# Earlier start of two output projections on the tensor engine, and the constant loads moved to the scalar engine's DMA queue

A Trainium2 kernel in raw Bass, reviewed for correctness before it was run.

## The reference

~~~python
import numpy as np
import jax
import jax.numpy as jnp
def _softmax(x, axis=-1):
    return jax.nn.softmax(x, axis=axis)
def _gelu(x):
    return jax.nn.gelu(x, approximate=True)
def _silu(x):
    return jax.nn.silu(x)
def _sigmoid(x):
    return jax.nn.sigmoid(x)
def _layernorm(x, axis=-1, eps=1e-05):
    m = jnp.mean(x, axis=axis, keepdims=True)
    v = jnp.var(x, axis=axis, keepdims=True)
    return (x - m) / jnp.sqrt(v + eps)
def _scatter_add(tgt, idx, src, axis=0):
    return tgt.at[idx].add(src)
def _segment_sum(src, seg, n):
    return jax.ops.segment_sum(src, seg, n)
kernel_name = 'mk_xattn_seq_d2_seqx_r2_cbe095'
def setup_inputs(seed: int=0):
    np.random.seed(seed)
    _w = jnp.asarray
    def _rec_inputs():
        import jax
        import jax.numpy as jnp
        _rk = jax.random.key(seed)
        x = -0.0005207 + 1.001 * jax.random.normal(jax.random.fold_in(_rk, 1), (4, 1024, 512), jnp.float32)
        _lenS = 1024 - jax.random.randint(jax.random.fold_in(_rk, 7), (4,), 0, max(1, 1024 // 4) + 1, jnp.int32)
        _lenS2 = 64 - jax.random.randint(jax.random.fold_in(_rk, 8), (4,), 0, max(1, 64 // 4) + 1, jnp.int32)
        _ctx_1024P = jax.random.normal(jax.random.fold_in(_rk, 11), (4, 16, 512), jnp.float32)
        _ctx_1024c = jax.random.dirichlet(jax.random.fold_in(_rk, 511), 0.3 * jnp.ones((16,), jnp.float32), (4, 64))
        _ctx_1024t = jnp.einsum('bsk,bkd->bsd', _ctx_1024c, _ctx_1024P)
        _ctx_1024t = _ctx_1024t * jax.lax.rsqrt(jnp.mean(jnp.square(_ctx_1024t)) + 1e-12) * 0.953939
        ctx_1024 = -0.000514642 + 1.00011 * (_ctx_1024t + 0.3 * jax.random.normal(jax.random.fold_in(_rk, 611), (4, 64, 512), jnp.float32))
        fside_Bx16xSxS2_0 = -1.47943e-05 + 1.00017 * jax.random.normal(jax.random.fold_in(_rk, 12), (4, 16, 1024, 64), jnp.float32)
        return (x, ctx_1024, fside_Bx16xSxS2_0)
    x, ctx_1024, fside_Bx16xSxS2_0 = _rec_inputs()
    def _L0_xattn_setup():
        import jax, jax.numpy as jnp
        import numpy as np
        N_HEADS = 16
        D_MODEL = 512
        D_K = 64
        D_V = 64
        LN_EPS = 1e-06
        key = jax.random.key(seed)
        ks = jax.random.split(key, 16)
        B, L, D = (4, 256, D_MODEL)
        s = 1.0 / np.sqrt(D)
        return {'q': jax.random.normal(ks[0], (B, L, D), jnp.float32), 'k': jax.random.normal(ks[1], (B, L, D), jnp.float32), 'v': jax.random.normal(ks[2], (B, L, D), jnp.float32), 'bias': jax.random.normal(ks[3], (B, N_HEADS, L, L), jnp.float32), 'graph_attn_bias': jax.random.normal(ks[4], (B, N_HEADS, L, L), jnp.float32), 'wq': jax.random.normal(ks[5], (D, N_HEADS * D_K), jnp.float32) * s, 'bq': jnp.zeros((N_HEADS * D_K,), jnp.float32), 'wk': jax.random.normal(ks[6], (D, N_HEADS * D_K), jnp.float32) * s, 'bk': jnp.zeros((N_HEADS * D_K,), jnp.float32), 'wv': jax.random.normal(ks[7], (D, N_HEADS * D_V), jnp.float32) * s, 'bv': jnp.zeros((N_HEADS * D_V,), jnp.float32), 'wo': jax.random.normal(ks[8], (N_HEADS * D_V, D), jnp.float32) * s, 'bo': jnp.zeros((D,), jnp.float32), 'ln_g': jnp.ones((D,), jnp.float32), 'ln_b': jnp.zeros((D,), jnp.float32)}
    _L0_xattn_all = _L0_xattn_setup()
    _L0_xattn_in = {k: v for k, v in _L0_xattn_all.items() if k in ('wq', 'bq', 'wk', 'bk', 'wv', 'bv', 'wo', 'bo', 'ln_g', 'ln_b')}
    del _L0_xattn_all
    def _L1_xattn_setup():
        import jax, jax.numpy as jnp
        import numpy as np
        B, N, M, D, H = (2, 1024, 77, 512, 16)
        DH = D // H
        SCALE = DH ** (-0.5)
        EPS = 1e-05
        def _round_ste(x):
            return x + jax.lax.stop_gradient(jnp.round(x) - x)
        def _fq(x, delta, zp, n_bits):
            xi = _round_ste(x / delta) + zp
            xq = jnp.clip(xi, 0.0, 2.0 ** n_bits - 1.0)
            return (xq - zp) * delta
        def _ln(x, g, b):
            mu = jnp.mean(x, -1, keepdims=True)
            var = jnp.var(x, -1, keepdims=True)
            return (x - mu) * jax.lax.rsqrt(var + EPS) * g + b
        def _attn(x, ctx, wq, wk, wv, wo, bo, dq, dk, dv, dw):
            b, n, _ = x.shape
            m = ctx.shape[1]
            q = (x @ wq).reshape(b, n, H, DH).transpose(0, 2, 1, 3)
            k = (ctx @ wk).reshape(b, m, H, DH).transpose(0, 2, 1, 3)
            v = (ctx @ wv).reshape(b, m, H, DH).transpose(0, 2, 1, 3)
            sim = jnp.einsum('bhid,bhjd->bhij', _fq(q, dq, 128.0, 8), _fq(k, dk, 128.0, 8)) * SCALE
            attn = jax.nn.softmax(sim, axis=-1)
            out = jnp.einsum('bhij,bhjd->bhid', _fq(attn, dw, 0.0, 8), _fq(v, dv, 128.0, 8))
            out = out.transpose(0, 2, 1, 3).reshape(b, n, D)
            return out @ wo + bo
        key = jax.random.key(seed)
        ks = jax.random.split(key, 16)
        w = lambda k, s: jax.random.normal(k, s, jnp.float32) * 0.02
        d = lambda v: jnp.full((1,), v, jnp.float32)
        return {'x': jax.random.normal(ks[0], (B, N, D), jnp.float32), 'context': jax.random.normal(ks[1], (B, M, D), jnp.float32), 'ln1_g': jnp.ones((D,), jnp.float32), 'ln1_b': jnp.zeros((D,), jnp.float32), 'ln2_g': jnp.ones((D,), jnp.float32), 'ln2_b': jnp.zeros((D,), jnp.float32), 'ln3_g': jnp.ones((D,), jnp.float32), 'ln3_b': jnp.zeros((D,), jnp.float32), 'a1_wq': w(ks[2], (D, D)), 'a1_wk': w(ks[3], (D, D)), 'a1_wv': w(ks[4], (D, D)), 'a1_wo': w(ks[5], (D, D)), 'a1_bo': jnp.zeros((D,), jnp.float32), 'a2_wq': w(ks[6], (D, D)), 'a2_wk': w(ks[7], (D, D)), 'a2_wv': w(ks[8], (D, D)), 'a2_wo': w(ks[9], (D, D)), 'a2_bo': jnp.zeros((D,), jnp.float32), 'ff_w1': w(ks[10], (D, 8 * D)), 'ff_b1': jnp.zeros((8 * D,), jnp.float32), 'ff_w2': w(ks[11], (4 * D, D)), 'ff_b2': jnp.zeros((D,), jnp.float32), 'd_q1': d(0.02), 'd_k1': d(0.02), 'd_v1': d(0.02), 'd_w1': d(1.0 / 255.0), 'd_q2': d(0.02), 'd_k2': d(0.02), 'd_v2': d(0.02), 'd_w2': d(1.0 / 255.0)}
    _L1_xattn_all = _L1_xattn_setup()
    _L1_xattn_in = {k: v for k, v in _L1_xattn_all.items() if k in ('ln1_g', 'ln1_b', 'ln2_g', 'ln2_b', 'ln3_g', 'ln3_b', 'a1_wq', 'a1_wk', 'a1_wv', 'a1_wo', 'a1_bo', 'a2_wq', 'a2_wk', 'a2_wv', 'a2_wo', 'a2_bo', 'ff_w1', 'ff_b1', 'ff_w2', 'ff_b2', 'd_q1', 'd_k1', 'd_v1', 'd_w1', 'd_q2', 'd_k2', 'd_v2', 'd_w2')}
    del _L1_xattn_all
    return {'x': x, 'ctx_1024': ctx_1024, 'fside_Bx16xSxS2_0': fside_Bx16xSxS2_0, 'L0_xattn_wq': _L0_xattn_in['wq'], 'L0_xattn_bq': _L0_xattn_in['bq'], 'L0_xattn_wk': _L0_xattn_in['wk'], 'L0_xattn_bk': _L0_xattn_in['bk'], 'L0_xattn_wv': _L0_xattn_in['wv'], 'L0_xattn_bv': _L0_xattn_in['bv'], 'L0_xattn_wo': _L0_xattn_in['wo'], 'L0_xattn_bo': _L0_xattn_in['bo'], 'L0_xattn_ln_g': _L0_xattn_in['ln_g'], 'L0_xattn_ln_b': _L0_xattn_in['ln_b'], 'L1_xattn_ln1_g': _L1_xattn_in['ln1_g'], 'L1_xattn_ln1_b': _L1_xattn_in['ln1_b'], 'L1_xattn_ln2_g': _L1_xattn_in['ln2_g'], 'L1_xattn_ln2_b': _L1_xattn_in['ln2_b'], 'L1_xattn_ln3_g': _L1_xattn_in['ln3_g'], 'L1_xattn_ln3_b': _L1_xattn_in['ln3_b'], 'L1_xattn_a1_wq': _L1_xattn_in['a1_wq'], 'L1_xattn_a1_wk': _L1_xattn_in['a1_wk'], 'L1_xattn_a1_wv': _L1_xattn_in['a1_wv'], 'L1_xattn_a1_wo': _L1_xattn_in['a1_wo'], 'L1_xattn_a1_bo': _L1_xattn_in['a1_bo'], 'L1_xattn_a2_wq': _L1_xattn_in['a2_wq'], 'L1_xattn_a2_wk': _L1_xattn_in['a2_wk'], 'L1_xattn_a2_wv': _L1_xattn_in['a2_wv'], 'L1_xattn_a2_wo': _L1_xattn_in['a2_wo'], 'L1_xattn_a2_bo': _L1_xattn_in['a2_bo'], 'L1_xattn_ff_w1': _L1_xattn_in['ff_w1'], 'L1_xattn_ff_b1': _L1_xattn_in['ff_b1'], 'L1_xattn_ff_w2': _L1_xattn_in['ff_w2'], 'L1_xattn_ff_b2': _L1_xattn_in['ff_b2'], 'L1_xattn_d_q1': _L1_xattn_in['d_q1'], 'L1_xattn_d_k1': _L1_xattn_in['d_k1'], 'L1_xattn_d_v1': _L1_xattn_in['d_v1'], 'L1_xattn_d_w1': _L1_xattn_in['d_w1'], 'L1_xattn_d_q2': _L1_xattn_in['d_q2'], 'L1_xattn_d_k2': _L1_xattn_in['d_k2'], 'L1_xattn_d_v2': _L1_xattn_in['d_v2'], 'L1_xattn_d_w2': _L1_xattn_in['d_w2']}
def reference(x, ctx_1024, fside_Bx16xSxS2_0, L0_xattn_wq, L0_xattn_bq, L0_xattn_wk, L0_xattn_bk, L0_xattn_wv, L0_xattn_bv, L0_xattn_wo, L0_xattn_bo, L0_xattn_ln_g, L0_xattn_ln_b, L1_xattn_ln1_g, L1_xattn_ln1_b, L1_xattn_ln2_g, L1_xattn_ln2_b, L1_xattn_ln3_g, L1_xattn_ln3_b, L1_xattn_a1_wq, L1_xattn_a1_wk, L1_xattn_a1_wv, L1_xattn_a1_wo, L1_xattn_a1_bo, L1_xattn_a2_wq, L1_xattn_a2_wk, L1_xattn_a2_wv, L1_xattn_a2_wo, L1_xattn_a2_bo, L1_xattn_ff_w1, L1_xattn_ff_b1, L1_xattn_ff_w2, L1_xattn_ff_b2, L1_xattn_d_q1, L1_xattn_d_k1, L1_xattn_d_v1, L1_xattn_d_w1, L1_xattn_d_q2, L1_xattn_d_k2, L1_xattn_d_v2, L1_xattn_d_w2):
    import jax
    import jax.numpy as jnp
    def _L0_xattn_ref(q, k, v, bias, graph_attn_bias, wq, bq, wk, bk, wv, bv, wo, bo, ln_g, ln_b):
        import jax, jax.numpy as jnp
        import numpy as np
        N_HEADS = 16
        D_MODEL = 512
        D_K = 64
        D_V = 64
        LN_EPS = 1e-06
        B, Lq, D = q.shape
        H, dk, dv = (N_HEADS, D_K, D_V)
        residual = q
        qh = (q @ wq + bq).reshape(B, Lq, H, dk).transpose(0, 2, 1, 3)
        kh = (k @ wk + bk).reshape(B, k.shape[1], H, dk).transpose(0, 2, 1, 3)
        vh = (v @ wv + bv).reshape(B, v.shape[1], H, dv).transpose(0, 2, 1, 3)
        scores = jnp.einsum('bhqd,bhkd->bhqk', qh / np.sqrt(dk).astype(qh.dtype), kh)
        scores = scores + bias + graph_attn_bias
        weights = jax.nn.softmax(scores, axis=-1)
        ctx = jnp.einsum('bhqk,bhkd->bhqd', weights, vh)
        ctx = ctx.transpose(0, 2, 1, 3).reshape(B, Lq, H * dv)
        out = ctx @ wo + bo + residual
        mu = jnp.mean(out, axis=-1, keepdims=True)
        var = jnp.var(out, axis=-1, keepdims=True)
        out = (out - mu) * jax.lax.rsqrt(var + LN_EPS) * ln_g + ln_b
        return out
    def _L1_xattn_ref(x, context, ln1_g, ln1_b, ln2_g, ln2_b, ln3_g, ln3_b, a1_wq, a1_wk, a1_wv, a1_wo, a1_bo, a2_wq, a2_wk, a2_wv, a2_wo, a2_bo, ff_w1, ff_b1, ff_w2, ff_b2, d_q1, d_k1, d_v1, d_w1, d_q2, d_k2, d_v2, d_w2):
        import jax, jax.numpy as jnp
        import numpy as np
        B, N, M, D, H = (2, 1024, 77, 512, 16)
        DH = D // H
        SCALE = DH ** (-0.5)
        EPS = 1e-05
        def _round_ste(x):
            return x + jax.lax.stop_gradient(jnp.round(x) - x)
        def _fq(x, delta, zp, n_bits):
            xi = _round_ste(x / delta) + zp
            xq = jnp.clip(xi, 0.0, 2.0 ** n_bits - 1.0)
            return (xq - zp) * delta
        def _ln(x, g, b):
            mu = jnp.mean(x, -1, keepdims=True)
            var = jnp.var(x, -1, keepdims=True)
            return (x - mu) * jax.lax.rsqrt(var + EPS) * g + b
        def _attn(x, ctx, wq, wk, wv, wo, bo, dq, dk, dv, dw):
            b, n, _ = x.shape
            m = ctx.shape[1]
            q = (x @ wq).reshape(b, n, H, DH).transpose(0, 2, 1, 3)
            k = (ctx @ wk).reshape(b, m, H, DH).transpose(0, 2, 1, 3)
            v = (ctx @ wv).reshape(b, m, H, DH).transpose(0, 2, 1, 3)
            sim = jnp.einsum('bhid,bhjd->bhij', _fq(q, dq, 128.0, 8), _fq(k, dk, 128.0, 8)) * SCALE
            attn = jax.nn.softmax(sim, axis=-1)
            out = jnp.einsum('bhij,bhjd->bhid', _fq(attn, dw, 0.0, 8), _fq(v, dv, 128.0, 8))
            out = out.transpose(0, 2, 1, 3).reshape(b, n, D)
            return out @ wo + bo
        h1 = _ln(x, ln1_g, ln1_b)
        x = _attn(h1, h1, a1_wq, a1_wk, a1_wv, a1_wo, a1_bo, d_q1, d_k1, d_v1, d_w1) + x
        h2 = _ln(x, ln2_g, ln2_b)
        x = _attn(h2, context, a2_wq, a2_wk, a2_wv, a2_wo, a2_bo, d_q2, d_k2, d_v2, d_w2) + x
        h3 = _ln(x, ln3_g, ln3_b)
        hg = h3 @ ff_w1 + ff_b1
        a, g = jnp.split(hg, 2, axis=-1)
        x = a * jax.nn.gelu(g, approximate=False) @ ff_w2 + ff_b2 + x
        return x
    x = _L0_xattn_ref(x, ctx_1024, ctx_1024, fside_Bx16xSxS2_0, fside_Bx16xSxS2_0, L0_xattn_wq, L0_xattn_bq, L0_xattn_wk, L0_xattn_bk, L0_xattn_wv, L0_xattn_bv, L0_xattn_wo, L0_xattn_bo, L0_xattn_ln_g, L0_xattn_ln_b)
    x = _L1_xattn_ref(x, ctx_1024, L1_xattn_ln1_g, L1_xattn_ln1_b, L1_xattn_ln2_g, L1_xattn_ln2_b, L1_xattn_ln3_g, L1_xattn_ln3_b, L1_xattn_a1_wq, L1_xattn_a1_wk, L1_xattn_a1_wv, L1_xattn_a1_wo, L1_xattn_a1_bo, L1_xattn_a2_wq, L1_xattn_a2_wk, L1_xattn_a2_wv, L1_xattn_a2_wo, L1_xattn_a2_bo, L1_xattn_ff_w1, L1_xattn_ff_b1, L1_xattn_ff_w2, L1_xattn_ff_b2, L1_xattn_d_q1, L1_xattn_d_k1, L1_xattn_d_v1, L1_xattn_d_w1, L1_xattn_d_q2, L1_xattn_d_k2, L1_xattn_d_v2, L1_xattn_d_w2)
    return x
_drawn_inputs = setup_inputs
def setup_inputs(seed=0):
    import zlib
    import numpy as np
    out = dict(_drawn_inputs(seed))
    spreads = {'L0_xattn_bq': (0.0, 0.1),
     'L0_xattn_bk': (0.0, 2.0),
     'L0_xattn_bv': (0.0, 0.1),
     'L0_xattn_bo': (0.0, 0.1),
     'L0_xattn_ln_g': (1.0, 0.2),
     'L0_xattn_ln_b': (0.0, 0.1),
     'L1_xattn_ln1_g': (1.0, 0.6),
     'L1_xattn_ln1_b': (0.0, 0.8),
     'L1_xattn_ln2_g': (1.0, 0.6),
     'L1_xattn_ln2_b': (0.0, 2.0),
     'L1_xattn_ln3_g': (1.0, 0.6),
     'L1_xattn_ln3_b': (0.0, 2.0),
     'L1_xattn_a1_bo': (0.0, 0.476),
     'L1_xattn_a2_bo': (0.0, 0.509),
     'L1_xattn_ff_b1': (0.0, 0.8),
     'L1_xattn_ff_b2': (0.0, 0.476)}
    factors = {'L1_xattn_a1_wq': 8.0,
     'L1_xattn_a1_wk': 8.0,
     'L1_xattn_a1_wv': 8.0,
     'L1_xattn_a1_wo': 8.0,
     'L1_xattn_a2_wq': 17.911,
     'L1_xattn_a2_wk': 6.815}
    for name, (base, spread) in spreads.items():
        noise = np.random.default_rng([zlib.crc32(name.encode()), seed]).standard_normal(out[name].shape)
        drawn = base * np.exp(spread * noise) if base else spread * noise
        out[name] = jnp.asarray(drawn.astype(out[name].dtype))
    for name, factor in factors.items():
        out[name] = (out[name] * factor).astype(out[name].dtype)
    return out
~~~

## The kernel before

This version passed the check below.

Parts that the change does not touch are left out, as marked.

~~~python
from contextlib import ExitStack
import concourse.bass as bass
from concourse import mybir
F32 = mybir.dt.float32
F32R = mybir.dt.float32r
BF16 = mybir.dt.bfloat16
FP16 = mybir.dt.float16
ALU = mybir.AluOpType
ACT = mybir.ActivationFunctionType
AX = mybir.AxisListType.X
P = 128
B, S, D = 4, 1024, 512
SC = 64
H = 16
DK0, DH = 64, 32
CH = 512
NC = S // CH
NT = CH // P
KT = D // P
PAIRS = H // 2
HG = H // 4
FF = 2048
FT = FF // P
KEYT = S // P
UNITS = HG * NT * 4
ROUND = 12582912.0
HALF = 1024.0
EPS0, EPS1 = 1e-6, 1e-5
Q_LOW, Q_HIGH = -128.0, 127.0
W_HIGH = 255.0
RAW, SPLIT = 2, 2
# ... lines 32 to 45 left out
BLOCKS = weight_blocks()
NBLK = len(BLOCKS)
A_BLK = 7
C_BLK = (NBLK - 6 - NC * A_BLK) // NC
FIRST_A = [6 + A_BLK * c for c in range(NC)]
LO_BY_DVE = (1, 2, 3, 4, 5, 6)
HI_BY_ACT = LO_BY_DVE + tuple(n + 4 for n in FIRST_A)
DOWN = (7, 10, 13, 14)
FIRST_C = [6 + NC * A_BLK + C_BLK * c for c in range(NC)]
# ... lines 55 to 86 left out
FILL, FILLS = bank_fills()
def tmp_order():
    order = []
    for c in range(NC):
        order += [("q0", c, m) for m in range(PAIRS)] + [("h1T", c, k) for k in range(KT)]
    for c in range(NC):
        for kind in ("a1", "h2T", "a2", "h3T"):
            order += [(kind, c, k) for k in range(4)]
    return {key: n for n, key in enumerate(order)}
TMP = tmp_order()
def norm_order():
    order = []
    for c in range(NC):
        for t in range(NT):
            order += [(2 * c, t), (2 * c + 1, t)]
    order += [(j, t) for j in range(2 * NC, 4 * NC) for t in range(NT)]
    return {key: n for n, key in enumerate(order)}
NORM = norm_order()
def block_ends():
    ends = [("k0", 0), ("k0", 1), ("v0", 0), ("v0", 1), ("k2",), ("v2",)]
    partial = 0
    for c in range(NC):
        ends += [("q0", c, 3), ("q0", c, 7), ("o0", c, NT - 1), ("o0", c, NT - 1),
                 ("q1", c, HG - 1), ("k1", c, HG - 1), ("v1", c, NT - 1)]
    for c in range(NC):
        ends += [("o1", c, NT - 1), ("q2", c, HG - 1), ("o2", c, NT - 1)]
        up = [("a", c, 2 * i + 1) for i in range(FF // 256)]
        down = [("partial", partial + j) for j in range(3)] + [("f2", c, NT - 1)]
        partial += 3
        ends += up[0:4] + down[0:1] + up[4:6] + down[1:2] + up[6:8] + down[2:4]
    return ends, partial
BLOCK_END, PARTIALS = block_ends()
ORDER = {key: n for n, key in enumerate(FILL)}
N_CONST = 7 + 9 + 8
class Signal:
    def __init__(self, sem, per_batch, credit=0):
        self.sem, self.per_batch, self.credit = sem, per_batch, credit
    def at(self, b, k):
        assert k + self.credit >= 1
        return b * self.per_batch + (k + self.credit)
def build(nc, a, out):
    ctx = ExitStack()
    with ctx:
        def sb(name, shape, dt=F32):
            return ctx.enter_context(nc.sbuf_tensor(name, shape, dt))
        def sem(name):
            return ctx.enter_context(nc.semaphore(name))
        def signal(name, per_batch, credit=0):
            return Signal(sem(name), per_batch, credit)
        w_raw = [sb(f"w_raw{i}", [P, 4, 512]) for i in range(RAW)]
        w_hi = [sb(f"w_hi{i}", [P, 4, 512], F32R) for i in range(SPLIT)]
        w_lo = [sb(f"w_lo{i}", [P, 4, 512], F32R) for i in range(SPLIT)]
        x = sb("x", [P, NC * NT, D])
        q1 = sb("q1", [P, HG, S], BF16)
        k1 = sb("k1", [P, HG, S], BF16)
        v1 = sb("v1", [P, KEYT, D], BF16)
        ht_hi = sb("ht_hi", [P, KT, CH], F32R)
        ht_lo = sb("ht_lo", [P, KT, CH], F32R)
        tmp = [sb(f"tmp{i}", [P, CH]) for i in range(2)]
        k0_hi = sb("k0_hi", [P, PAIRS, P], F32R)
# ... lines 147 to 150 left out
        v2 = sb("v2", [P, PAIRS, 2 * DH], BF16)
        rows = {n: sb(f"row_{n}", [P, a[n].shape[0]]) for n in
                ("L0_xattn_bv", "L0_xattn_bo", "L0_xattn_ln_g", "L0_xattn_ln_b", "L1_xattn_a1_bo",
                 "L1_xattn_a2_bo", "L1_xattn_ff_b2")}
        cols = {n: sb(f"col_{n}", [P, a[n].shape[0] // P]) for n in
                ("L0_xattn_bq", "L0_xattn_bk", "L1_xattn_ln1_g", "L1_xattn_ln1_b", "L1_xattn_ln2_g",
                 "L1_xattn_ln2_b", "L1_xattn_ln3_g", "L1_xattn_ln3_b", "L1_xattn_ff_b1")}
# ... lines 158 to 180 left out
        def scope(items):
            with ExitStack() as s:
                return [s.enter_context(nc.sbuf_tensor(n, sh, dt)) for n, sh, dt in items]
# ... lines 184 to 192 left out
        NE, NH = 8, 4
# ... lines 194 to 207 left out
        psum = ctx.enter_context(nc.psum_tensor("psum", [P, 8, 512], F32))
# ... lines 209 to 256 left out
        def wait_block_split(eng, b, n):
            if n in LO_BY_DVE:
                eng.wait_ge(w_split_dve.sem, w_split_dve.at(b, LO_BY_DVE.index(n) + 1))
            else:
                eng.wait_ge(w_split.sem, w_split.at(b, before(LO_BY_DVE, n + 1)))
        def wait_block_used(eng, b, n):
            kind, *rest = BLOCK_END[n]
            back = 0 if n >= 0 else 1
            if kind == "partial":
                eng.wait_ge(partial.sem, partial.at(b, rest[0] + 1 - back * PARTIALS))
            else:
                i, m = FILL[BLOCK_END[n]]
                eng.wait_ge(filled[i].sem, filled[i].at(b, m + 1 - back * FILLS[i]))
        def wait_split(eng, b, key):
            eng.wait_ge(tmp_used.sem, tmp_used.at(b, TMP[key] + 1))
        def halves(row, c1, c2, w):
            src = a[w][row:row + 512]
            return [src[:, c1:c1 + 256].rearrange("(k p) n -> p k n", p=P),
                    src[:, c2:c2 + 256].rearrange("(k p) n -> p k n", p=P)]
        W_NAMES = {"q0": "L0_xattn_wq", "k0": "L0_xattn_wk", "v0": "L0_xattn_wv", "o0": "L0_xattn_wo",
                   "q1": "L1_xattn_a1_wq", "k1": "L1_xattn_a1_wk", "v1": "L1_xattn_a1_wv", "o1": "L1_xattn_a1_wo",
                   "q2": "L1_xattn_a2_wq", "k2": "L1_xattn_a2_wk", "v2": "L1_xattn_a2_wv", "o2": "L1_xattn_a2_wo",
                   "f1": "L1_xattn_ff_w1", "f2": "L1_xattn_ff_w2"}
        block = ctx.enter_context(nc.Block())
        @block.sync
        def _(sp):
            n_const = 0
            for n, t in rows.items():
                sp.dma_start(t[:], a[n].partition_broadcast(P)).then_inc(consts_loaded, 16)
                n_const += 1
            for n, t in cols.items():
                sp.dma_start(t[:], a[n].rearrange("(m p) -> p m", p=P), allow_slow_non_contiguous=True).then_inc(consts_loaded, 16)
                n_const += 1
            for i, n in enumerate(deltas):
                sp.dma_start(delta[:, i:i + 1], a[n].partition_broadcast(P)).then_inc(consts_loaded, 16)
                n_const += 1
            assert n_const == N_CONST
            with sp.Fori(0, B) as b:
                def load_block(n):
                    wait_block_split(sp, b, n - RAW)
                    name, row, c1, c2 = BLOCKS[n]
                    for i, src in enumerate(halves(row, c1, c2, W_NAMES[name])):
                        sp.dma_start(w_raw[n % RAW][:, :, 256 * i:256 * i + 256], src).then_inc(raw_loaded[n % RAW].sem, 16)
                def load_bias(c, m):
                    n = c * PAIRS + m
                    if n >= 2:
                        wait_emptied(sp, b, ("s0", (n - 2) // PAIRS, (n - 2) % PAIRS))
                    for h in range(2):
                        src = a["fside"][bass.ds(b, 1), 2 * m + h, c * CH:(c + 1) * CH, :]
                        sp.dma_start(fbias[n % 2][:, :, h, :], src.rearrange("o (t p) s -> p (o t) s", p=P)
                                     ).then_inc(f_loaded[n % 2].sem, 16)
                def load_x(c):
                    sp.wait_ge(out_stored[c].sem, out_stored[c].at(b, 0))
                    sp.dma_start(x[:, c * NT:(c + 1) * NT, :],
                                 a["x"][bass.ds(b, 1), c * CH:(c + 1) * CH, :].rearrange("o (t p) d -> p (o t) d", p=P)
                                 ).then_inc(x_loaded[c].sem, 16)
                load_block(0)
                load_block(1)
                wait_block_used(sp, b, -2)
                sp.dma_start(ctx_sb[:], a["ctx"][bass.ds(b, 1)].rearrange("o s d -> (o s) d")).then_inc(ctx_loaded.sem, 16)
                load_x(0)
                for n in range(2, 6):
# ... lines 319 to 337 left out
            for c in range(NC):
                sp.wait_ge(out_stored[c].sem, 16 + 16 * B)
        @block.gpsimd
        def _(pool):
# ... lines 342 to 347 left out
            with pool.Fori(0, B) as b:
# ... lines 349 to 385 left out
                for c in range(NC):
                    n0 = FIRST_A[c]
                    if n0 not in LO_BY_DVE:
                        split(n0)
                    wait_filled(pool, b, ("xT", c, KT - 1))
                    add_bias(c, "L0_xattn_bo")
                    split(n0 + 1)
# ... lines 393 to 411 left out
                for c in range(NC):
                    n = FIRST_C[c]
                    split(n)
                    for u in range(UNITS):
                        if u == 8:
                            split(n + 1)
# ... lines 418 to 428 left out
                        pool.sem_inc(waits_over, 1)
                        e = e2[t % 2][:]
                        r = rr[t % 2][:].rearrange("p (h o) -> p h o", o=1).broadcast_to((P, H, SC))
                        pool.tensor_tensor(e, e, r, ALU.mult).then_inc(scaled2.sem, 1)
                        pool.wait_ge(scaled2.sem, scaled2.at(b, c * NT + t + 1))
                        if t >= 2:
                            wait_filled(pool, b, ("p2T", c, t - 2))
                        pool.sem_inc(waits_over, 1)
                        pool.tensor_scalar(w2[t % 2][:], e.rearrange("p h s -> p (h s)"), 1.0, HALF, ALU.mult, ALU.add
                                           ).then_inc(w2_ready.sem, 1)
                    split_hi(n + 3)
                    for t in range(NT):
                        split_lo(n + 3, slice(t, t + 1))
                        rsqrt(2 * NC + 2 * c + 1, t)
                    split(n + 4)
                    wait_normalised(NC + 2 * c + 2)
                    add_bias(c, "L1_xattn_ff_b2")
                    for i in range(5, C_BLK):
                        split(n + i)
        @block.scalar
        def _(act):
            act.wait_ge(consts_ready, 1)
            act.sem_inc(out_stored[0].sem, 16)
            act.sem_inc(out_stored[1].sem, 16)
            with act.Fori(0, B) as b:
                def to_tmp(key, hi, view=lambda v: v, **kw):
                    n = TMP[key]
                    wait_filled(act, b, key)
                    act.wait_ge(tmp_used.sem, tmp_used.at(b, n + 1 - 2))
                    i = FILL[key][0]
                    act.activation(hi, view(bank(i)), ACT.Identity, **kw)
                    act.activation(tmp[n % 2][:], bank(i), ACT.Identity, **kw).then_inc(emptied[i].sem, 1)
                def norm_T(kind, c, g, bb):
                    for k in range(KT):
                        key = (kind, c, k)
                        to_tmp(key, ht_hi[:, k, :], scale=cols[g][:, k:k + 1], bias=cols[bb][:, k:k + 1])
                def block_hi(n):
                    act.wait_ge(raw_loaded[n % RAW].sem, raw_loaded[n % RAW].at(b, 32 * (n // RAW + 1)))
                    wait_block_used(act, b, n - SPLIT)
                    act.activation(w_hi[n % SPLIT][:], w_raw[n % RAW][:], ACT.Copy).then_inc(w_hi_act.sem, 1)
                def to_rows(key, dst):
                    wait_filled(act, b, key)
                    i = FILL[key][0]
                    act.activation(dst, bank(i)[0:SC, :], ACT.Copy).then_inc(emptied[i].sem, 1)
                wait_filled(act, b, ("ctxT",))
                src = bank(0)[:, 0:KT * SC].rearrange("p (k s) -> p k s", s=SC)
                act.activation(ht_hi[:, :, 0:SC], src, ACT.Copy)
                act.activation(ht_hi[:, :, SC:2 * SC], src, ACT.Copy).then_inc(xhi_done.sem, 1)
                block_hi(1)
                block_hi(2)
                to_rows(("k0", 0), k_rows[0][:])
                block_hi(3)
                to_rows(("k0", 1), k_rows[1][:])
                block_hi(4)
                block_hi(5)
                to_rows(("k2",), k_rows[2][:])
                block_hi(6)
                for c in range(NC):
                    for k in range(KT):
                        wait_filled(act, b, ("xT", c, k))
                        act.activation(ht_hi[:, k, :], bank(k), ACT.Copy).then_inc(xhi_done.sem, 1)
                    for s in range(PAIRS + 5):
                        if s < PAIRS:
# ... lines 492 to 502 left out
                        if 0 <= m < PAIRS:
                            wait_filled(act, b, ("c0", c, m))
                            act.activation(c0_hi[:, m, :], bank(6 + m % 2), ACT.Copy).then_inc(chi_done.sem, 1)
                    block_hi(FIRST_A[c] + 4)
                    norm_T("h1T", c, "L1_xattn_ln1_g", "L1_xattn_ln1_b")
# ... lines 508 to 547 left out
        def _(dve):
# ... lines 549 to 562 left out
            dve.memset(v2[:], 0.0)
            dve.wait_ge(consts_loaded, 16 * N_CONST)
            dve.reciprocal(inv[:], delta[:])
            for i in range(2):
# ... lines 567 to 572 left out
            dve.tensor_copy(ident16[:], ident[:])
            dve.tensor_scalar(nscale[:], scale[:], -1.0, None, ALU.mult).then_inc(consts_ready, 1)
            for s in [tmp_used] + emptied:
                dve.sem_inc(s.sem, s.credit)
            restart()
            with dve.Fori(0, B) as b:
                count = {"qt": 0}
                def emptied_bank(ins, key):
                    return ins.then_inc(emptied[FILL[key][0]].sem, 1)
                def lo_part(lo, v, hi):
                    return dve.tensor_tensor(lo, v, hi.bitcast(F32), ALU.subtract)
                def take_rest(key, hi, lo, view=lambda v: v):
                    wait_emptied(dve, b, key)
                    lo_part(lo, view(tmp[TMP[key] % 2][:]), hi).then_inc(tmp_used.sem, 1)
                def block_lo(n):
                    dve.wait_ge(w_hi_act.sem, w_hi_act.at(b, HI_BY_ACT.index(n) + 1))
# ... lines 589 to 622 left out
                for half in range(2):
                    wait_filled(dve, b, ("v0", half))
                    emptied_bank(dve.tensor_tensor(kv_tmp[half][:], bank(3 + half),
                                                   rows["L0_xattn_bv"][:, 512 * half:512 * half + 512], ALU.add), ("v0", half))
                    wait_emptied(dve, b, ("v0", half))
                    t = kv_tmp[half][:].rearrange("p (m h s) -> p m h s", h=2, s=DK0)
                    ms = slice(4 * half, 4 * half + 4)
# ... lines 630 to 655 left out
                def variance(c, t, eps):
# ... lines 657 to 659 left out
                    landed()
                    dve.tensor_scalar(ve[:, t:t + 1], mv[:, t, 1:2], eps, None, ALU.add).then_inc(var_ready.sem, 1)
                def wait_rstd(j, t):
                    dve.wait_ge(rstd_ready.sem, rstd_ready.at(b, NORM[j, t] + 1))
# ... lines 664 to 682 left out
                for c in range(NC):
                    for k in range(KT):
                        key = ("xT", c, k)
                        wait_filled(dve, b, key)
                        dve.wait_ge(xhi_done.sem, xhi_done.at(b, 1 + c * KT + k + 1))
                        emptied_bank(lo_part(ht_lo[:, k, :], bank(k), ht_hi[:, k, :]), key)
                    for s in range(PAIRS + 5):
# ... lines 690 to 740 left out
                    for m in range(HG):
                        quantise(("q1", c, m), CH, inv[:, 0:1], lambda t: unround(q1[:, m, here], t)).then_inc(qkv1_ready.sem, 1)
                    for m in range(HG):
                        quantise(("k1", c, m), CH, inv[:, 1:2], lambda t: unround(k1[:, m, here], t)).then_inc(qkv1_ready.sem, 1)
                    for t in range(NT):
                        quantise(("v1", c, t), D, inv[:, 2:3], lambda v: unround(v1[:, c * NT + t, :], v)).then_inc(qkv1_ready.sem, 1)
                for c in range(NC):
                    for s in range(UNITS + 15):
                        u = s - 9
                        if 0 <= u < UNITS:
                            wait_filled(dve, b, ("p1T", c, u))
                            if u % 4 == 0 and u >= 8:
                                hg, t = divmod(u // 4 - 2, 4)
                                if t == 3:
                                    wait_filled(dve, b, ("a1", c, hg))
                                else:
                                    dve.wait_ge(w1T_used.sem, w1T_used.at(b, (c * HG + hg) * 3 + t + 1))
# ... lines 758 to 760 left out
                        if s < UNITS:
                            wait_filled(dve, b, ("s1", c, s))
                            i = FILL["s1", c, s][0]
                            dve.tensor_reduce(mx1[:, s % 4:s % 4 + 1], psum[:, i:i + 2, :].rearrange("p i n -> p (i n)"),
                                              AX, ALU.max).then_inc(maxed1.sem, 1)
                        g = (s - 5) // 4
                        if s >= 5 and (s - 5) % 4 == 0 and g < UNITS // 4:
                            at = slice(4 * (g % 2), 4 * (g % 2) + 4)
                            wait_emptied(dve, b, ("s1", c, 4 * g + 3))
                            link(dve.tensor_scalar(den1[:, at], sum1[:, at], delta[:, 3:4], None, ALU.mult))
                            landed()
# ... lines 772 to 778 left out
                    for m in range(HG):
                        quantise(("q2", c, m), CH, inv[:, 4:5], lambda t: unround(q2T[:, m, :], t)).then_inc(q2_ready.sem, 1)
                    for s in range(NT + 3):
                        if s < NT:
# ... lines 783 to 816 left out
                    for i in range(FT):
# ... lines 818 to 824 left out
                        if i % 4 == 0 and j >= 2:
                            wait_block_used(dve, b, FIRST_C[c] + DOWN[j - 2])
                        hi, lo = u_hi[j % 2][:, i % 4, :], u_lo[j % 2][:, i % 4, :]
                        link(dve.tensor_copy(hi, prod[i % 2][:]))
                        landed()
                        lo_part(lo, prod[i % 2][:], hi).then_inc(u_ready.sem, 1)
                    wait_bias(NC + 3 * c + 2)
                    for t in range(NT):
# ... lines 833 to 835 left out
        def _(pe):
# ... lines 837 to 840 left out
            with pe.Fori(0, B) as b:
                def wait_empty(key):
                    i, n = FILL[key]
                    pe.wait_ge(emptied[i].sem, emptied[i].at(b, n))
                def wait_bank(i, key):
                    n = sum(1 for k in FILL if FILL[k][0] == i and ORDER[k] < ORDER[key])
                    pe.wait_ge(emptied[i].sem, emptied[i].at(b, n))
                def done(ins, key):
                    return ins.then_inc(filled[FILL[key][0]].sem, 1)
                def wait_block(n):
                    wait_block_split(pe, b, n)
                def part(ins):
                    return ins.then_inc(partial.sem, 1)
                def three(o, s_hi, s_lo, m_hi, m_lo, first, last):
                    pe.matmul(o, s_hi, m_hi, start=first, stop=False)
                    pe.matmul(o, s_hi, m_lo, start=False, stop=False)
                    return pe.matmul(o, s_lo, m_hi, start=False, stop=last)
                def w_cols(n, k, cs):
                    return w_hi[n % SPLIT][:, k, cs], w_lo[n % SPLIT][:, k, cs]
                def feature_major(o, n, cs, width=CH, wait=lambda k: None):
                    for k in range(KT):
                        wait(k)
                        ins = three(o, *w_cols(n, k, cs), ht_hi[:, k, 0:width], ht_lo[:, k, 0:width], k == 0, k == KT - 1)
                    return ins
                def token_major(o, n, t, hi, lo, k0=0, first=True, last=True, wait=lambda k: None):
                    q = slice(t * P, t * P + P)
                    for k in range(4):
                        wait(k)
                        ins = three(o, hi[:, k0 + k, q], lo[:, k0 + k, q], *w_cols(n, k, slice(0, 512)),
                                    first and k == 0, last and k == 3)
                    return ins
                count = {"z": 0}
                def transposes(kind, c, t, row):
                    for k in range(KT):
                        key = (kind, c, k)
                        if t == 0:
                            wait_empty(key)
                        ins = pe.transpose(bank(FILL[key][0])[:, t * P:t * P + P], row[:, k * P:k * P + P], ident[:])
                        if t == NT - 1:
                            done(ins, key)
                def norm_T(kind, c, t):
                    count["z"] += 1
                    pe.wait_ge(z_ready.sem, z_ready.at(b, count["z"]))
                    transposes(kind, c, t, z[:, t, :])
                def when_split(kind, c, first):
                    return (lambda k: wait_split(pe, b, (kind, c, k))) if first else (lambda k: None)
                pe.wait_ge(ctx_loaded.sem, ctx_loaded.at(b, 16))
                wait_empty(("ctxT",))
                pe.sem_inc(waits_over, 1)
                for k in range(KT):
                    ins = pe.transpose(bank(0)[:, k * SC:k * SC + SC], ctx_sb[:, k * P:k * P + P], ident[0:SC, 0:SC])
                done(ins, ("ctxT",))
                wait_emptied(pe, b, ("ctxT",))
                def context_product(n, key):
                    wait_block(n)
                    wait_empty(key)
                    done(token_major(bank(FILL[key][0]), n, 0, ht_hi, ht_lo), key)
                def transpose_keys(key, rows_of, n_tiles):
                    wait_empty(key)
                    pe.sem_inc(waits_over, 1)
                    for m in range(n_tiles):
                        ins = pe.transpose(bank(FILL[key][0])[:, m * SC:m * SC + SC], rows_of(m), ident[0:SC, 0:SC])
                    done(ins, key)
                context_product(0, ("k0", 0))
                context_product(1, ("k0", 1))
                context_product(2, ("v0", 0))
                wait_emptied(pe, b, ("k0", 1))
                transpose_keys(("k0T",), lambda m: k_rows[m // 4][:, m % 4 * P:m % 4 * P + P], PAIRS)
                context_product(3, ("v0", 1))
# ... lines 910 to 913 left out
                for c in range(NC):
# ... lines 915 to 920 left out
                    for s in range(PAIRS + 5):
                        if s < PAIRS:
                            if s % 4 == 0:
                                wait_block(n0 + s // 4)
                            key = ("q0", c, s)
                            wait_empty(key)
                            split = (lambda k: wait_emptied(pe, b, ("xT", c, k))) if s == 0 else (lambda k: None)
                            done(feature_major(bank(s % 2), n0 + s // 4, slice(s % 4 * P, s % 4 * P + P), wait=split), key)
                        m = s - 1
                        if 0 <= m < PAIRS:
# ... lines 931 to 933 left out
                            for t in range(NT):
                                q = slice(t * P, t * P + P)
                                ins = three(bank(2 + m % 2)[:, q], q0_hi[m % 2][:, q], q0_lo[m % 2][:, q],
                                            k0_hi[:, m, :], k0_lo[:, m, :], True, True)
                            done(ins, key)
                        m = s - 4
                        if 0 <= m < PAIRS:
                            key = ("p0T", c, m)
                            pe.wait_ge(p0_ready.sem, p0_ready.at(b, c * PAIRS + m + 1))
                            wait_empty(key)
                            for t in range(NT):
                                ins = pe.transpose(bank(4 + m % 2)[:, t * P:t * P + P],
                                                   e0[m % 4][:, t, :, :].rearrange("p h s -> p (h s)"), ident[:])
                            done(ins, key)
                        m = s - 5
                        if 0 <= m < PAIRS:
                            key = ("c0", c, m)
                            wait_emptied(pe, b, ("p0T", c, m))
                            wait_empty(key)
                            done(three(bank(6 + m % 2), v0_hi[:, m, :], v0_lo[:, m, :], p0_hi[m % 2][:], p0_lo[m % 2][:],
                                       True, True), key)
                    for s in range(NT + 2):
                        if s < NT:
                            key = ("o0", c, s)
                            wait_empty(key)
                            for half in range(2):
                                split = (lambda k: wait_emptied(pe, b, ("c0", c, 4 * half + k))) if s == 0 else (lambda k: None)
                                if s == 0:
                                    wait_block(n0 + 2 + half)
                                ins = token_major(bank(s), n0 + 2 + half, s, c0_hi, c0_lo, 4 * half, half == 0, half == 1, split)
                            done(ins, key)
                        if s >= 2:
                            norm_T("h1T", c, s - 2)
                    for i, kind in enumerate(("q1", "k1")):
                        wait_block(n0 + 4 + i)
                        for m in range(HG):
                            key = (kind, c, m)
                            wait_empty(key)
                            done(feature_major(bank(FILL[key][0]), n0 + 4 + i, slice(m * P, m * P + P),
                                               wait=when_split("h1T", c, i == 0 and m == 0)), key)
                    wait_block(n0 + 6)
                    for t in range(NT):
                        key = ("v1", c, t)
                        wait_empty(key)
                        done(token_major(bank(t), n0 + 6, t, ht_hi, ht_lo), key)
                for c in range(NC):
                    pe.wait_ge(qkv1_ready.sem, qkv1_ready.at(b, NC * 12))
                    for i in (1, 3, 5):
                        wait_bank(i, ("s1", c, 0))
                    for s in range(UNITS + 13):
                        if s < UNITS:
                            hg, t, h = s // 16, s // 4 % 4, s % 4
                            p = slice(DH * h, DH * h + DH)
                            q = c * CH + t * P
                            wait_empty(("s1", c, s))
                            for i in range(2):
                                ins = pe.matmul(bank(FILL["s1", c, s][0] + i), q1[p, hg, q:q + P], k1[p, hg, 512 * i:512 * i + 512],
                                                start=True, stop=True)
                            done(ins, ("s1", c, s))
                        u = s - 8
                        if 0 <= u < UNITS:
                            pe.wait_ge(w1_ready.sem, w1_ready.at(b, c * UNITS + u + 1))
                            wait_empty(("p1T", c, u))
                            for k in range(KEYT):
                                ins = pe.transpose(bank(FILL["p1T", c, u][0]).bitcast(FP16)[:, k * P:k * P + P],
                                                   w1[u % NH][:, k * P:k * P + P], ident16[:])
                            done(ins, ("p1T", c, u))
                        g, part4 = divmod(s - 13, 4)
                        if s >= 13 and g < UNITS // 4:
                            hg, t = g // 4, g % 4
                            if part4 == 0:
                                wait_emptied(pe, b, ("p1T", c, 4 * g + 3))
                                if t == 0:
                                    wait_empty(("a1", c, hg))
                            for k in (2 * part4, 2 * part4 + 1):
                                for h in range(4):
                                    hd = DH * (4 * hg + h)
                                    ins = pe.matmul(bank(FILL["a1", c, hg][0])[DH * h:DH * h + DH, t * P:t * P + P], v1[:, k, hd:hd + DH],
                                                    w1T[4 * (g % 2) + h][:, k, :], start=(k == 0), stop=(k == KEYT - 1))
                            if part4 == 3:
                                if t == 3:
                                    done(ins, ("a1", c, hg))
                                else:
                                    ins.then_inc(w1T_used.sem, 1)
                    def out_projection(kind, n, wait, norm):
                        wait_block(n)
                        for s in range(NT + 2):
                            if s < NT:
                                key = (kind, c, s)
                                wait_empty(key)
                                done(token_major(bank(s), n, s, ht_hi, ht_lo, wait=lambda k: wait(s, k)), key)
                            if s >= 2:
                                norm_T(norm, c, s - 2)
                    n0 = FIRST_C[c]
                    out_projection("o1", n0, lambda t, k: wait_split(pe, b, ("a1", c, k)) if t == 0 else None, "h2T")
                    wait_block(n0 + 1)
                    for m in range(HG):
                        key = ("q2", c, m)
                        wait_empty(key)
                        done(feature_major(bank(m), n0 + 1, slice(m * P, m * P + P), wait=when_split("h2T", c, m == 0)), key)
                    pe.wait_ge(q2_ready.sem, q2_ready.at(b, c * HG + HG))
                    for i in (5, 7):
                        wait_bank(i, ("s2", c, 0))
                    for s in range(NT + 3):
                        if s < NT:
                            key = ("s2", c, s)
                            wait_empty(key)
                            for m in range(HG):
                                o = psum[:, FILL[key][0] + m // 2, 256 * (m % 2):256 * (m % 2) + 256]
                                ins = pe.matmul(o, q2T[:, m, s * P:s * P + P], k2[:, m, :], start=True, stop=True)
                            done(ins, key)
                        t = s - 2
                        if 0 <= t < NT:
# ... lines 1047 to 1049 left out
                            for k in range(PAIRS):
                                ins = pe.transpose(bank(t % 2).bitcast(FP16)[:, k * P:k * P + P], w2[t % 2][:, k * P:k * P + P], ident16[:])
                            done(ins, key)
                        t = s - 3
                        if t >= 0:
# ... lines 1055 to 1057 left out
                            for m in range(PAIRS):
                                p = 64 * (m % 2)
                                ins = pe.matmul(bank(2 + t % 2)[p:p + 64, m // 2 * P:m // 2 * P + P], v2[:, m, :], w2T[t % 2][:, m, :],
                                                start=True, stop=True)
                            done(ins, key)
                    out_projection("o2", n0 + 2, lambda t, k: wait_split(pe, b, ("a2", c, t)) if k == 0 else None, "h3T")
                    def up(n, i8):
                        wait_block(n)
                        for i2 in range(2):
                            i = 2 * i8 + i2
                            for kind, at in (("g", 256), ("a", 0)):
                                key = (kind, c, i)
                                wait_empty(key)
                                done(feature_major(bank(FILL[key][0]), n, slice(at + i2 * P, at + i2 * P + P),
                                               wait=when_split("h3T", c, i == 0 and kind == "g")), key)
                    def down(n, j):
                        wait_block(n)
# ... lines 1075 to 1088 left out
NAMES = ["x", "ctx_1024", "fside_Bx16xSxS2_0", "L0_xattn_wq", "L0_xattn_bq", "L0_xattn_wk", "L0_xattn_bk", "L0_xattn_wv",
# ... lines 1090 to 1095 left out
SHORT = {"ctx_1024": "ctx", "fside_Bx16xSxS2_0": "fside"}
def kernel(**inputs):
# ... lines 1098 to 1102 left out
    for name in NAMES:
        v = np.ascontiguousarray(inputs[name])
        arrays[f"in_{name}"] = v
        aps[SHORT.get(name, name)] = nc.dram_tensor(f"in_{name}", v.shape, mybir.dt.from_np(v.dtype), kind="ExternalInput").ap()
    out = nc.dram_tensor("out", (B, S, D), F32, kind="ExternalOutput").ap()
# ... lines 1108 to 1110 left out
~~~

## The change

The change fills idle tensor-engine time at the tail of two attention phases. For the first `EARLY = 2` token tiles, the `o0` projection runs its first weight half inside the last steps of the head-pair loop, and the `o1` projection runs its first three feature tiles inside the last steps of the unit loop. The rest of each accumulation stays in its old place and closes the group. The 24 constant loads are issued from the scalar queue, so the sync queue can start on the first weight blocks at once.

~~~diff
--- before.py
+++ after.py
@@ -116,8 +116,9 @@
         ends += up[0:4] + down[0:1] + up[4:6] + down[1:2] + up[6:8] + down[2:4]
     return ends, partial
 BLOCK_END, PARTIALS = block_ends()
 ORDER = {key: n for n, key in enumerate(FILL)}
+EARLY = 2
 N_CONST = 7 + 9 + 8
 class Signal:
     def __init__(self, sem, per_batch, credit=0):
         self.sem, self.per_batch, self.credit = sem, per_batch, credit
@@ -279,19 +280,8 @@
                    "f1": "L1_xattn_ff_w1", "f2": "L1_xattn_ff_w2"}
         block = ctx.enter_context(nc.Block())
         @block.sync
         def _(sp):
-            n_const = 0
-            for n, t in rows.items():
-                sp.dma_start(t[:], a[n].partition_broadcast(P)).then_inc(consts_loaded, 16)
-                n_const += 1
-            for n, t in cols.items():
-                sp.dma_start(t[:], a[n].rearrange("(m p) -> p m", p=P), allow_slow_non_contiguous=True).then_inc(consts_loaded, 16)
-                n_const += 1
-            for i, n in enumerate(deltas):
-                sp.dma_start(delta[:, i:i + 1], a[n].partition_broadcast(P)).then_inc(consts_loaded, 16)
-                n_const += 1
-            assert n_const == N_CONST
             with sp.Fori(0, B) as b:
                 def load_block(n):
                     wait_block_split(sp, b, n - RAW)
                     name, row, c1, c2 = BLOCKS[n]
@@ -446,8 +436,19 @@
                     for i in range(5, C_BLK):
                         split(n + i)
         @block.scalar
         def _(act):
+            n_const = 0
+            for n, t in rows.items():
+                act.dma_start(t[:], a[n].partition_broadcast(P)).then_inc(consts_loaded, 16)
+                n_const += 1
+            for n, t in cols.items():
+                act.dma_start(t[:], a[n].rearrange("(m p) -> p m", p=P), allow_slow_non_contiguous=True).then_inc(consts_loaded, 16)
+                n_const += 1
+            for i, n in enumerate(deltas):
+                act.dma_start(delta[:, i:i + 1], a[n].partition_broadcast(P)).then_inc(consts_loaded, 16)
+                n_const += 1
+            assert n_const == N_CONST
             act.wait_ge(consts_ready, 1)
             act.sem_inc(out_stored[0].sem, 16)
             act.sem_inc(out_stored[1].sem, 16)
             with act.Fori(0, B) as b:
@@ -861,11 +862,11 @@
                     for k in range(KT):
                         wait(k)
                         ins = three(o, *w_cols(n, k, cs), ht_hi[:, k, 0:width], ht_lo[:, k, 0:width], k == 0, k == KT - 1)
                     return ins
-                def token_major(o, n, t, hi, lo, k0=0, first=True, last=True, wait=lambda k: None):
+                def token_major(o, n, t, hi, lo, k0=0, first=True, last=True, wait=lambda k: None, ks=range(4)):
                     q = slice(t * P, t * P + P)
-                    for k in range(4):
+                    for k in ks:
                         wait(k)
                         ins = three(o, hi[:, k0 + k, q], lo[:, k0 + k, q], *w_cols(n, k, slice(0, 512)),
                                     first and k == 0, last and k == 3)
                     return ins
@@ -951,13 +952,22 @@
                             wait_emptied(pe, b, ("p0T", c, m))
                             wait_empty(key)
                             done(three(bank(6 + m % 2), v0_hi[:, m, :], v0_lo[:, m, :], p0_hi[m % 2][:], p0_lo[m % 2][:],
                                        True, True), key)
+                        t = s - (PAIRS + 2)
+                        if 0 <= t < EARLY:
+                            if t == 0:
+                                wait_block(n0 + 2)
+                                for m in (2, 3):
+                                    wait_emptied(pe, b, ("c0", c, m))
+                            wait_empty(("o0", c, t))
+                            token_major(bank(t), n0 + 2, t, c0_hi, c0_lo, 0, True, False)
                     for s in range(NT + 2):
                         if s < NT:
                             key = ("o0", c, s)
-                            wait_empty(key)
-                            for half in range(2):
+                            if s >= EARLY:
+                                wait_empty(key)
+                            for half in range(s < EARLY, 2):
                                 split = (lambda k: wait_emptied(pe, b, ("c0", c, 4 * half + k))) if s == 0 else (lambda k: None)
                                 if s == 0:
                                     wait_block(n0 + 2 + half)
                                 ins = token_major(bank(s), n0 + 2 + half, s, c0_hi, c0_lo, 4 * half, half == 0, half == 1, split)
@@ -1014,15 +1024,27 @@
                                 if t == 3:
                                     done(ins, ("a1", c, hg))
                                 else:
                                     ins.then_inc(w1T_used.sem, 1)
+                        if s >= UNITS + 4 and (s - UNITS) % 3 == 1 and (s - UNITS - 4) // 3 < EARLY:
+                            t = (s - UNITS - 4) // 3
+                            if t == 0:
+                                wait_emptied(pe, b, ("s1", c, UNITS - 1))
+                                wait_block(FIRST_C[c])
+                                wait_split(pe, b, ("a1", c, KT - 2))
+                            wait_empty(("o1", c, t))
+                            token_major(bank(t), FIRST_C[c], t, ht_hi, ht_lo, 0, True, False, ks=range(KT - 1))
                     def out_projection(kind, n, wait, norm):
                         wait_block(n)
                         for s in range(NT + 2):
                             if s < NT:
                                 key = (kind, c, s)
-                                wait_empty(key)
-                                done(token_major(bank(s), n, s, ht_hi, ht_lo, wait=lambda k: wait(s, k)), key)
+                                if kind == "o1" and s < EARLY:
+                                    done(token_major(bank(s), n, s, ht_hi, ht_lo, first=False, wait=lambda k: wait(s, k),
+                                                     ks=(KT - 1,)), key)
+                                else:
+                                    wait_empty(key)
+                                    done(token_major(bank(s), n, s, ht_hi, ht_lo, wait=lambda k: wait(s, k)), key)
                             if s >= 2:
                                 norm_T(norm, c, s - 2)
                     n0 = FIRST_C[c]
                     out_projection("o1", n0, lambda t, k: wait_split(pe, b, ("a1", c, k)) if t == 0 else None, "h2T")
~~~

## The check

The check is the build for the chip, then a run in the instruction-level simulator with its race detector on. The run must end, and the outputs must be finite and agree with the reference within bounds. The ways it can end:

A. it passes
B. a data race: two accesses to the same memory (SBUF, PSUM or DRAM) that nothing orders, a PSUM bank conflict among them
C. a semaphore race: a wait that different increments can meet, or an increment or clear that is not ordered with a wait and can change what the wait sees
D. deadlock or hang: instructions wait on each other for ever, whether the build finds the cycle, the simulator stops, or the run times out
E. NaN or inf turns up in an output or on the way
F. wrong values: finite, but they differ from the reference by more than the check allows
G. a read of memory that was never written or still holds another tile's data, or an access out of bounds
H. the build refuses the kernel: no space, an operand or instruction that the hardware rules do not allow, or a check of the builder such as low-precision accumulation
I. the chip stops the program with an error

## The review, before the run

**Early `o0`: trips and banks.** The head-pair loop runs s = 0..12, so `t = s - (PAIRS + 2)` gives t = 0 at s = 10 and t = 1 at s = 11. The targets are banks 0 and 1. Their last fills are `q0` 6 and 7, issued at s = 6 and 7. `wait_empty(("o0", c, t))` still stands before the first matmul. What remains in the loop (`p0T` 7, `c0` 6 and 7) goes to banks 5, 6 and 7, so no start flag there can clear the open groups.

**Early `o0`: operands.** The first half needs `c0` 0..3. The waits on `c0` 2 and 3 cover 0 and 1, which use the same two banks earlier. They add nothing new, because `c0` 4 and 5 already needed those banks empty. The second half at s = 0 waits for `c0` 4..7 through `split`.

**Early `o0`: flags and weights.** `range(s < EARLY, 2)` leaves only half 1, with `half == 0` false, so nothing restarts and k = 3 stops. Tiles 2 and 3 run both halves as before. Block `n0 + 2` is not reused until `("o0", c, NT - 1)`, and `n0 + 3` takes the other slot.

**Early `o1`: trips and banks.** The condition holds at s = 68 (t = 0) and s = 71 (t = 1) only; s = 74 gives 2, which is not below `EARLY`. Scores use pairs (0,1), (2,3), (4,5), as `for i in (1, 3, 5)` shows. That leaves 6 and 7 for `p1T` and `a1`. Odd banks are not counted for `s1`, so bank 1 is the trap. Emptying the score pair on banks 0 and 1 counts on bank 0, which `wait_empty(("o1", c, 0))` covers before t = 1 runs. The explicit wait on `s1` 63 also stands. Even if the pair rotation continues across c, bank 0's wait covers the last user of that pair.

**Early `o1`: operands.** k = 0..2 needs `a1` 0..2; `wait_split(pe, b, ("a1", c, KT - 2))` waits for the vector engine's third remainder. `ht_hi[:, 3]` and `ht_lo[:, 3]`, which the scalar and vector engines write later, are disjoint. The final k = 3 waits on `a1` 3 at t = 0. `first=False` with `ks=(KT-1,)` continues the sum and stops it. `h2T` overwrites `ht` only after later PE work.

**Deadlock, `o1`.** At s = 68 the PE has issued `p1T` 60 and, earlier in the same step, the `w1T_used` increment for group 13. The vector engine can therefore finish its step 69. `a1` 2 was filled at s = 60. The vector loop ends at step 78 and must take `a1` 3 by then, so with a period of 16 it takes `a1` 2 by step 62. `FIRST_C[c]` is split before the pool's unit loop.

**Deadlock, `o0`.** The new early wait is `wait_block(n0 + 2)`. That split needs block `n0` released by `q0` 3, long past. All `s0` products are issued by s = 8, so a pool order that puts the split behind the softmax work still advances. The pool lines are not shown. A dependence on `p0T` 7 or `c0` 6..7 would hang, but nothing suggests one. This place deserves the least trust.

**Counts.** Early matmuls carry no increment. Each `done` still fires once per key, so `filled` and `emptied` values are unchanged.

**Accumulation semantics.** The PSUM page of the Trainium skill says a starting matmul clears written-bits only in its own bank and quadrants. Groups left open in banks 0 and 1 survive work elsewhere; `a1` already stayed open across transposes this way.

**Constants.** All 24 DMAs still add 16 to `consts_loaded`, and the vector engine waits for `16 * N_CONST` before raising `consts_ready`. The scalar engine issues them before its own wait on `consts_ready`, so there is no cycle. The DMA page of the Trainium skill lists Activation as a hardware-descriptor issuer for plain copies. Sync loads keep their own credit waits.

**Numerics.** The order of products within each sum is unchanged.

A 0.91, B 0.02, C 0.01, D 0.03, E 0.005, F 0.01, G 0.005, H 0.01, I 0.00

Forecast: A

## The result

The version passed the check.

## Which parts matter

Each of these was run through the same check:

- the change without its part at lines 283 to 293 (from `n_const = 0`) of the kernel before: failed with a data race ("RaceCondition: Single-core race (core 0) / WRITE(row_L0_xattn_bv) without proper synchronization with prior op WRITE(row_L0_xattn_bv) that updates consts_loaded to 16, but this WRITE only waited on consts_loaded >= 0. Both are SDMA packets (numbered per (queue, engine) ring, over the whole run, in the order their producers registered them): prior is packets on HWDGE queue of SP (qSPDynamicHW) engines 0,1,2,3,4,5,6,7,8,9,10,11,12,13,14,15 (#0 on engine 0); current is packets on HWDGE queue of Activation (qActDynamicHW) engines 0,1,2,3,4,5,6,7,8,9,10,11,12")
- the change without its part at lines 1018 to 1024 (from `def out_projection(kind, n, wait, norm):`) of the kernel before: passed the check

## Why

**Constants: one issuer, one write per tile.** The 24 loads now run on the scalar queue, and the sync copy is gone. The run that kept both copies failed: the scalar queue's `WRITE(row_L0_xattn_bv)` raced the sync queue's write of the same row, having "only waited on consts_loaded >= 0". Deleting the sync loop is therefore part of the move. With both copies there would also be 48 increments of 16 against a wait for `16 * N_CONST` = 384, so that wait would no longer mean that every constant had landed. The detector stopped on the double write first.

No order that was relied on is lost by leaving sync. The vector engine waits `dve.wait_ge(consts_loaded, 16 * N_CONST)` and then raises `consts_ready`. The scalar engine issues its loads before `act.wait_ge(consts_ready, 1)`. Putting that wait ahead of the loads would be a cycle (not run).

**Early `o1`: the partial sum.** `UNITS` is 64, so the condition holds at s = 68 (t = 0) and s = 71 (t = 1); s = 74 gives t = 2 and is refused. For these two tiles k = 0..2 is computed only here. In the final version `out_projection` adds only `ks=(KT - 1,)`, so the correct outputs show that the early products had the right operands and survived until k = 3.

The second run took out the part at lines 1018 to 1024. Line 1018 is where the early `o1` block is inserted, and 1023 and 1024 are the replaced lines of `out_projection`, so the part reads as the whole early `o1` change, block included. Its pass then shows that `o1` in its old place works beside the early `o0` and the moved constants. It says nothing about the early `o1` matmuls; only the run of the full change does.

`first=False` is not what prevents a restart: the start flag is `first and k == 0`, and k is 3. With `first=False`, giving that call k = 0 again would add that product twice; with `first` left true it would carry a start flag. Skipping the early product would leave out three of the four products and, with no start flag, could add onto what the bank still held. None of these was run.

**Early `o1`: bank 1 and operands.** A score pair is emptied on its lower bank's semaphore, which is why the code has `for i in (1, 3, 5)`. The `wait_empty` for tile 1 therefore need not see the last scores in bank 1. The wait on `("s1", c, UNITS - 1)`, and tile 0's wait on bank 0, come earlier in PE order.

Operands 0..2 are covered by `wait_split(pe, b, ("a1", c, KT - 2))`. `a1` 2 is filled at s = 13 + 47 = 60. Waiting for `KT - 1` instead would wait for a fill that the PE makes at s = 76, behind the wait itself: a hang (not run).

**Early `o0`.** It runs at s = 10 and 11 on banks 0 and 1, last filled by `q0` 6 and 7. Later work in the loop uses banks 5, 6 and 7. `c0` 0..3 are already out, since `c0` 4 and 5 needed their banks, and the code still waits on 2 and 3. `range(s < EARLY, 2)` then leaves half 1 alone, where `half == 0` is false and the sum continues.

**Weight slots.** The blocks are still released by `("o0", c, NT - 1)` and `("o1", c, NT - 1)`, after every early use.

**Not settled.** Early `o0` was never run without its parts. No run removed a single wait, so which waits are necessary is unknown. No time was shown.

## On a chip

The simulator pass leaves the speed on a chip open; nothing shown times either version. For the open sums, the PSUM page of the Trainium skill reports that on trn2 a starting matmul clears written-bits only in its own bank and quadrants, and the code keeps other starts out of banks 0 and 1 meanwhile (for `o1` the bank numbers of `p1T` and `a1` are in lines not shown, so there this rests on the passing run). That the scalar queue may issue plain copies rests on the skill's DMA page.

## The review in hindsight

The forecast of A was right. The deciding steps were the trip counts ("s = 68 (t = 0) and s = 71 (t = 1) only"), the remark that "bank 1 is the trap", and the check that `a1` 2 is filled at s = 60, before the early wait.

Two places were thinner than they read. "`first=False` with `ks=(KT-1,)` continues the sum" is right, but `ks` alone does the work: `first and k == 0` is already false at k = 3, whatever `first` is.

The deadlock paragraph also never worked out the new wait on `s1` 63. The shown code comes close to closing it. At its step 65 the vector engine waits for `("s1", c, 4 * g + 3)` with g = 15, which is unit 63, and then forms `den1` for units 60..63. The PE waits for `w1_ready` of unit 60 earlier in step 68. If that weight uses this `den1`, a link in lines not shown, the scores are already out. The passing run confirms there is no hang.

The constants paragraph counted 24 loads and checked for a cycle. It did not say that the deletion on sync carries the safety, which the run with both copies made plain.

## What to carry to other kernels

When loads move to another engine's queue, check that the old issuer's copy is gone: two queues that write the same tile with nothing ordering them race, and a wait for the old total of a semaphore that both raise no longer shows that every load has landed. When part of an accumulation is pulled forward, check that the later call covers exactly the missing products and that its start flag is false. A later call that redoes everything with a start flag does not use the early work, so read the code for it.
